# A change to a kernel

A Trainium2 kernel in raw Bass. Each change is traced through the code before it is run; then its result is given, and at the end why.

## The inputs

From the reference program:

~~~python
kernel_name = 'mk_adaln_attn_ffn_d1_seqx_r4_e64c4a'
~~~

The reference program's inputs, by name, type and shape:

~~~text
x: float32 [4, 512, 512]
fside_BxSxS_0: float32 [4, 512, 512]
cond_512: float32 [4, 128]
L0_cond_w: float32 [512]
L0_cond_u: float32 [512]
L0_attn_W_in: float32 [512, 512]
L0_attn_b_in: float32 [512]
L0_attn_W_decay: float32 [512, 512]
L0_attn_b_decay: float32 [512]
L0_attn_W_gate: float32 [512, 512]
L0_attn_b_gate: float32 [512]
L0_attn_W_out: float32 [512, 512]
L0_attn_b_out: float32 [512]
L0_attn_decay_bias: float32 [512]
L0_cond2_w: float32 [512]
L0_cond2_u: float32 [512]
L0_ffn_Wg: float32 [512, 8]
L0_ffn_w1: float32 [8, 512, 2048]
L0_ffn_w2: float32 [8, 2048, 512]
~~~

## The kernel

This version passes the check below. Parts that the changes do not touch are left out, as marked.

~~~python
from contextlib import ExitStack
import math
import concourse.bass as bass
from concourse import mybir
F32 = mybir.dt.float32
F32R = mybir.dt.float32r
BF16 = mybir.dt.bfloat16
I32 = mybir.dt.int32
U32 = mybir.dt.uint32
ALU = mybir.AluOpType
ACT = mybir.ActivationFunctionType
AX = mybir.AxisListType
P = 128
B, T, C = 4, 512, 512
CT = C // P
TT = T // P
NE, DFF, TOPK = 8, 2048, 2
CAP = math.ceil(1.25 * B * T * TOPK / NE)
# ... lines 19 to 27 left out
GATE_TILES = [(0, e) for e in range(CT)] + [(m, e) for e in range(CT) for m in (1, 2)]
IN_PSUM = 2
Z_COPIES = len(GATE_TILES) - IN_PSUM
def first_batch(b):
    return isinstance(b, int) and b == 0
def at_least(b, n):
    return not isinstance(b, int) or b >= n
class Steps:
    def __init__(self, eng, sem, base):
        self.eng, self.sem, self.base, self.n = eng, sem, base, 0
    def mark(self, ins):
        ins.then_inc(self.sem, 1)
        self.n += 1
    def wait(self):
        self.eng.wait_ge(self.sem, self.base + self.n)
    def do(self, ins):
        self.mark(ins)
        self.wait()
def build_program(nc, x, fside, cond, w1c, u1c, W_in, b_in, W_decay, b_decay, W_gate, b_gate,
# ... lines 47 to 49 left out
    with ExitStack() as ctx:
        def sb(name, shape, dt=F32):
            return ctx.enter_context(nc.sbuf_tensor(name, shape, dt))
# ... lines 53 to 55 left out
        with ExitStack() as early:
            cond_buffers = [early.enter_context(nc.sbuf_tensor(name, [P, 4, T], F32))
                            for name in ("spare", "k_and_exp_k", "euk", "eukv", "sums_even", "sums_odd")]
        with ExitStack() as early:
            gate_parts = [early.enter_context(nc.sbuf_tensor(name, [P, CT, C], F32R)) for name in (
# ... lines 61 to 67 left out
        with ExitStack() as phase:
            conditioning_and_routing(nc, phase, ident, counts, rows, cond_buffers, gate_parts, place0, load_sems,
# ... lines 70 to 74 left out
def load_chunk(sp, sem, raw1, raw2, w1, w2, e, c):
    hidden = slice(c * FC * P, (c + 1) * FC * P)
    sp.dma_start(raw1, w1[bass.ds(e, 1), :, hidden].rearrange("o (t p) f -> p (o t) f", p=P)).then_inc(sem, 16)
    sp.dma_start(raw2, w2[bass.ds(e, 1), hidden, :].rearrange("o (t p) n -> p (o t) n", p=P)).then_inc(sem, 16)
# ... lines 79 to 82 left out
def conditioning_and_routing(nc, ctx, ident, counts, rows, cond_buffers, gate_parts, place0, load_sems,
                             slots, out_rows, x, fside, cond, w1c, u1c,
                             W_in, b_in, W_decay, b_decay, W_gate, b_gate, W_out, b_out,
                             decay_bias, w2c, u2c, Wg, w1, w2):
    def sb(name, shape, dt=F32):
        return ctx.enter_context(nc.sbuf_tensor(name, shape, dt))
    def ps(name, shape, dt=F32):
        return ctx.enter_context(nc.psum_tensor(name, shape, dt))
    def sem(name):
        return ctx.enter_context(nc.semaphore(name))
    lower = sb("lower", [P, P], BF16)
    ones = sb("ones", [P, P], BF16)
    expert_no = sb("expert_no", [P, TT, NE])
    slot_base = sb("slot_base", [P, TT, NE])
    token_no = sb("token_no", [P, B * TT], U32)
    vec = sb("vec", [P, 9, CT])
    wm = sb("wm", [P, 4, CT, C])
    wg = sb("wg", [P, CT, NE])
    tf = sb("tf", [P, B])
    half_tf = sb("half_tf", [P, B])
    neg_scale = sb("neg_scale", [P, B])
    ew = sb("ew", [P, 2, CT])
    decay = sb("decay", [P, B * 2 * CT])
# ... lines 106 to 112 stand in the diff
    cap_k = sb("cap_k", [P, 1])
    bdec = sb("bdec", [P, CT])
    x_rows = rows[:, 0:TT, 0:C]
    f_rows = sb("f_rows", [P, TT, C])
    xT = sb("xT", [P, 2, CT, T])
    kT = cond_buffers[1][:, 0:2]
    ek = cond_buffers[1][:, 2:4]
    ekv = sb("ekv", [P, 2, T])
# ... lines 121 to 128 stand in the diff
    z_gate = sb("z_gate", [P, CT, T])
    x2_rows = sb("x2_rows", [P, TT, C])
    r2_rows = sb("r2_rows", [P, TT, ROW])
    logit = sb("logit", [P, TT, NE])
    top = sb("top", [P, TT, NE])
    top_i = sb("top_i", [P, TT, NE], U32)
    top_f = sb("top_f", [P, TT, NE])
    oh = sb("oh", [P, 2, TT, NE])
    sel = sb("sel", [P, TT, NE], BF16)
    carry = sb("carry", [P, NE], BF16)
    sel_sum = sb("sel_sum", [P, NE])
    pe_ = sb("prob", [P, TT, NE])
    psum_ = sb("prob_sum", [P, TT])
    slot_f = sb("slot_f", [P, TT, NE])
    slot_t = sb("slot_t", [P, TT, NE])
    dest_f = sb("dest_f", [P, 2, TT])
# ... lines 145 to 153 stand in the diff
    ps_pos = ps_small[:, 32:64].rearrange("p (i e) -> p i e", i=TT)
    ps_count = ps_small[:, 64:72]
    ps_decay = ps("ps_decay", [P, 512])[:, 0:B * 2 * CT]
    s_vec, s_w, s_f_in, s_x_in = sem("vec_in"), sem("w_in"), sem("f_in"), sem("x_in")
    s_init, s_x2_out, s_x2_free, s_disp = sem("slots_init"), sem("x2_out"), sem("x2_rows_free"), sem("dispatched")
    s_pool_setup, s_template, s_consts = sem("pool_setup"), sem("template"), sem("consts_ready")
    s_setup_v, s_setup_a = sem("setup_dve"), sem("setup_act")
    s_f_tp, s_x_tp, s_k, s_xT = sem("f_transposed"), sem("x_transposed"), sem("k_ready"), sem("xT_ready")
    s_ek, s_euk, s_ekv, s_eukv = sem("ek_ready"), sem("euk_ready"), sem("ekv_ready"), sem("eukv_ready")
# ... lines 163 to 169 stand in the diff
    s_rec_steps, s_y, s_wo, s_x2, s_sig2, s_r2 = (
        sem("recurrence_steps"), sem("y_ready"), sem("wout_done"), sem("x2_ready"), sem("sig2_ready"), sem("r2_ready"))
    s_to, s_ev_x2, s_ev_r2, s_logit = sem("rows_transposed"), sem("x2_rows_ready"), sem("r2_rows_ready"), sem("logits_done")
    s_route, s_shift, s_pexp, s_sel, s_pos, s_dest, s_count = (
        sem("route_steps"), sem("shift_ready"), sem("prob_exp"), sem("sel_ready"), sem("pos_done"), sem("dest_ready"), sem("count_done"))
    SETUP_MD2 = 17
    N_V = 9
    N_VEC = N_V + 1
    ROUTE_STEPS = 17 + 2 * TT
    vec_cond = z_gate[:, 0, :]
    vec_rows = z_gate[0:N_V * CT, 1, 0:P]
    block = ctx.enter_context(nc.Block())
# ... lines 182 to 188 stand in the diff
    @block.sync
    def _(sp):
        def load_f(b):
            sp.dma_start(f_rows[:], fside[bass.ds(b, 1)].rearrange("o (i p) c -> p (o i) c", p=P)).then_inc(s_f_in, 16)
        def load_x(b):
            sp.dma_start(x_rows, x[bass.ds(b, 1)].rearrange("o (i p) c -> p (o i) c", p=P)).then_inc(s_x_in, 16)
        def store(b):
            sp.wait_ge(s_ev_x2, TT * (b + 1))
            sp.dma_start(out_rows[bass.ds(b * T, T)].rearrange("(i p) c -> p i c", p=P), x2_rows[:]).then_inc(s_x2_out, 16)
            sp.wait_ge(s_x2_out, 16 * (b + 1))
            sp.sem_inc(s_x2_free, 1)
        def load_w(n):
            sp.dma_start(wm[:, n], (W_in, W_decay, W_gate, W_out)[n].rearrange("(t p) n -> p t n", p=P)).then_inc(s_w, 16)
        def clear_slots(first, last):
            for e in range(first, last):
                sp.dma_start(slots[e * CAP:(e + 1) * CAP, :].rearrange("(p i) c -> p i c", i=ST),
                             r2_rows[:, 0:1, :].to_broadcast([P, ST, ROW])).then_inc(s_init, 16)
        sp.sem_inc(s_x2_free, 1)
        sp.dma_start(vec_cond[:], cond.rearrange("b d -> (b d)").partition_broadcast(P)).then_inc(s_vec, 16)
        for n, vector in ((W1C, w1c), (W2C, w2c), (U1C, u1c), (U2C, u2c), (BIN, b_in), (BGATE, b_gate),
                          (BOUT, b_out), (BDEC, b_decay), (DBIAS, decay_bias)):
# ... lines 210 to 235 left out
        sp.wait_ge(s_mm, len(GATE_TILES) * B)
# ... lines 237 to 242 left out
        sp.wait_ge(s_f_in, 16 * (B + 1))
        sp.wait_ge(s_x2_out, 16 * B)
        sp.wait_ge(s_init, 16 * NE)
    @block.gpsimd
    def _(pool):
        g = nc.gpsimd
        setup = Steps(pool, s_pool_setup, 0)
        setup.mark(g.memset(ident[:], 0.0))
        setup.mark(g.memset(lower[:], 1.0))
        setup.do(g.memset(ones[:], 1.0))
        setup.mark(g.affine_select(out=ident[:], in_=ident[:], compare_op=ALU.not_equal, fill=1.0, base=0,
                                   pattern=[[-1, P]], channel_multiplier=1))
        setup.mark(g.affine_select(out=lower[:], in_=lower[:], compare_op=ALU.is_gt, fill=0.0, base=0,
                                   pattern=[[1, P]], channel_multiplier=-1))
        setup.mark(g.iota(expert_no[:], [[0, TT], [1, NE]], base=0, channel_multiplier=0,
                          allow_small_or_imprecise_dtypes=True))
        setup.mark(g.iota(slot_base[:], [[0, TT], [CAP, NE]], base=0, channel_multiplier=0,
                          allow_small_or_imprecise_dtypes=True))
        setup.mark(g.iota(token_no[:], [[P, B * TT]], base=0, channel_multiplier=1))
        g.memset(carry[:], 0.0).then_inc(s_consts, 1)
        def products(u, ct):
# ... lines 264 to 283 stand in the diff
                if s >= 1:
                    newton(b * CT + (s - 1), s - 1)
                if s < CT:
                    products(b * CT + (s + 1), (s + 1) % CT)
        def dispatch(b):
            pool.wait_ge(s_dest, b + 1)
            pool.wait_ge(s_init, 16 * NE)
            pool.wait_ge(s_disp, 16 * (1 + TT * TOPK * b))
            for i in range(TT):
                pool.wait_ge(s_ev_r2, TT * b + i + 1)
                pool.nop(nofuse=True)
                for k in range(TOPK):
                    pool.indirect_dma_start(
                        out=slots, out_offset=bass.IndirectOffsetOnAxis(ap=dest[:, k, i:i + 1], axis=0),
                        in_=r2_rows[:, i, :], in_offset=None, bounds_check=NE * CAP - 1, oob_is_err=False,
                    ).then_inc(s_disp, 16)
        products(0, 0)
        pool.wait_ge(s_template, 2)
        pool.dma_start(slots[0:CAP, :].rearrange("(p i) c -> p i c", i=ST),
                       r2_rows[:, 0:1, :].to_broadcast([P, ST, ROW])).then_inc(s_disp, 16)
        conditioning(0)
# ... lines 305 to 312 left out
    def _(pe):
        def transpose_f(b, ct):
            u = b * CT + ct
            if ct == 0:
                pe.wait_ge(s_f_in, 16 * (b + 1))
            if not (isinstance(u, int) and u == 0):
                pe.wait_ge(s_k, u)
            for i in range(TT):
                last = nc.tensor.transpose(ps_f[:, i * P:(i + 1) * P], f_rows[:, i, ct * P:(ct + 1) * P], ident[:])
            last.then_inc(s_f_tp, 1)
        def transpose_x(b, ct):
            if ct == 0:
                pe.wait_ge(s_x_in, 16 * (b + 1))
                if at_least(b, 2):
                    pe.wait_ge(s_ev_x2, TT * (b - 1))
            if not (first_batch(b) and ct == 0):
                pe.wait_ge(s_xT, b * CT + ct)
            for i in range(TT):
                last = nc.tensor.transpose(ps_x[:, i * P:(i + 1) * P], x_rows[:, i, ct * P:(ct + 1) * P], ident[:])
            last.then_inc(s_x_tp, 1)
        def gate(b, k):
# ... lines 334 to 356 stand in the diff
            for dt in range(CT):
                pe.wait_ge(s_y, CT * b + dt + 1)
                for e in range(CT):
                    if dt == 0 and e == 1:
                        pe.wait_ge(s_xT, CT * x_done)
                    if dt == 0 and e == 2:
                        pe.wait_ge(s_gates, CT * (b + 1))
                    last = nc.tensor.matmul(bank(e), wm[:, 3, dt, e * P:(e + 1) * P], z_gate[:, dt, :],
                                            start=(dt == 0), stop=(dt == CT - 1))
                    if dt == CT - 1:
                        last.then_inc(s_wo, 1)
        def x2_row(b, i):
            if i < 2:
                pe.wait_ge(s_x2, CT * (b + 1))
            else:
                pe.wait_ge(s_ev_x2, TT * b + i - 1)
            for ct in range(CT):
                last = nc.tensor.transpose(row_bank(i, 2)[:, ct * P:(ct + 1) * P], z_dec[:, ct, i * P:(i + 1) * P], ident[:])
            last.then_inc(s_to, 1)
        def r2_row(b, i, banks):
            if i < banks:
                pe.wait_ge(s_r2, b + 1)
# ... lines 379 to 381 left out
            for ct in range(CT):
                last = nc.tensor.transpose(row_bank(i, banks)[:, ct * P:(ct + 1) * P], sig[:, ct, i * P:(i + 1) * P], ident[:])
            last.then_inc(s_to, 1)
        def logits(b):
            pe.wait_ge(s_r2, b + 1)
            for i in range(TT):
                for ct in range(CT):
                    last = nc.tensor.matmul(ps_logit[:, i, :], sig[:, ct, i * P:(i + 1) * P], wg[:, ct, :],
# ... lines 390 to 423 left out
                    places(b - 2)
        pe.wait_ge(s_pool_setup, 8)
        pe.wait_ge(s_vec, 16 * N_VEC)
        nc.tensor.transpose(ps_small[:, 0:N_V * CT], vec_rows, ident[0:N_V * CT, 0:N_V * CT]).then_inc(s_vt, 1)
        transpose_f(0, 0)
        step(0, True, False, False)
        pe.wait_ge(s_consts, 2)
        pe.wait_ge(s_w, 16 * 5)
        step(1, True, True, False)
        with pe.Fori(2, B) as b:
            step(b, True, True, True)
        step(B, False, True, True)
        step(B + 1, False, False, True)
        pe.wait_ge(s_dest, B)
        nc.tensor.matmul(ps_count, ones[:], carry[:], start=True, stop=True).then_inc(s_count, 1)
    @block.scalar
    def _(act):
        a = nc.scalar
        def copy_f(b, ct):
            u = b * CT + ct
            act.wait_ge(s_f_tp, u + 1)
# ... lines 445 to 451 stand in the diff
            a.activation(kT[:, r], ps_f[:], ACT.Copy).then_inc(s_k, 1)
        def copy_x(b, ct):
            act.wait_ge(s_x_tp, b * CT + ct + 1)
            if ct == 0 and at_least(b, 2):
                act.wait_ge(s_x2, CT * (b - 1))
            act.nop(nofuse=True)
            a.activation(xT[:, bass.ds(b % 2, 1), ct, :], ps_x[:].rearrange("p (o t) -> p o t", o=1),
                         ACT.Copy).then_inc(s_xT, 1)
        def exps(b, ct):
            u, r = b * CT + ct, ct % 2
            act.wait_ge(s_k, u + 1)
            a.activation(ek[:, r], ek[:, r], ACT.Exp, scale=-1.0, bias=cap_k[:]).then_inc(s_ek, 1)
            for c in range(2):
                last = a.activation(euk[:, r, c], euk[:, r, c], ACT.Exp, scale=-1.0,
                                    bias=own_bias[:, col(b, c, ct)])
# ... lines 467 to 476 stand in the diff
                a.activation(recip0[:, c], recip0[:, c], ACT.Exp, scale=-1.0).then_inc(s_rec, 1)
        def gate_source(k):
            m, e = GATE_TILES[k]
            return (z_in, z_dec, z_gate)[m], (vec[:, BIN, e:e + 1], bdec[:, e:e + 1], vec[:, BGATE, e:e + 1])[m], e
        def gate_sum(b, k):
            if k == 0 and at_least(b, 1):
                act.wait_ge(s_wo, CT * b)
            if k == CT and at_least(b, 1):
                act.wait_ge(s_to, 2 * TT * (b - 1) + TT)
# ... lines 486 to 492 stand in the diff
        def gate_functions(b):
            act.wait_ge(s_z, Z_COPIES * (b + 1))
            for k in range(CT, len(GATE_TILES)):
                z, bias, e = gate_source(k)
                if k < Z_COPIES:
# ... lines 498 to 504 stand in the diff
            act.wait_ge(s_xT, CT * (b + 1))
            if at_least(b, 1):
                act.wait_ge(s_r1, b)
            if at_least(b, 2):
                act.wait_ge(s_to, 2 * TT * (b - 1))
            act.nop(nofuse=True)
            a.activation(sig[:], xT[:, bass.ds(b % 2, 1)].rearrange("p o c t -> p (o c) t"), ACT.Sigmoid).then_inc(s_sig1, 1)
        def sigmoid_x2(b, r1_done):
            act.wait_ge(s_x2, CT * (b + 1))
            act.wait_ge(s_r1, r1_done)
            a.activation(sig[:], z_dec[:], ACT.Sigmoid).then_inc(s_sig2, 1)
        def x2_row(b, i):
            if i == 0:
                act.wait_ge(s_x2_free, b + 1)
            act.wait_ge(s_to, 2 * TT * b + i + 1)
            a.activation(x2_rows[:, i], row_bank(i, 2)[:], ACT.Copy).then_inc(s_ev_x2, 1)
        def r2_row(b, i, banks):
            if i == 0:
                act.wait_ge(s_init, 16 * NE)
                act.wait_ge(s_disp, 16 * (1 + TT * TOPK * b))
            act.wait_ge(s_to, 2 * TT * b + TT + i + 1)
# ... lines 526 to 529 left out
        def step(b, cond, gates, tail):
# ... lines 531 to 543 left out
            if gates and not cond:
                act.wait_ge(s_ratio, 2 * B * CT)
                act.wait_ge(s_eukv, B * CT + 1)
                act.wait_ge(s_w, 16 * 5)
                act.wait_ge(s_r1, B)
                for n in range(3 * CT):
                    raw, high, _ = gate_piece(n)
                    a.activation(high, raw, ACT.Copy).then_inc(s_gh, 1)
# ... lines 552 to 598 left out
        setup = Steps(act, s_setup_a, 0)
        setup.do(a.activation(ew[:], vec[:, W1C:W2C + 1, :], ACT.Exp))
        setup.do(a.activation(ew[:], ew[:], ACT.Exp, scale=-1.0))
        act.wait_ge(s_setup_v, 5)
        setup.do(a.activation(tf[:], tf[:], ACT.Sigmoid))
# ... lines 604 to 606 left out
        setup.do(a.activation(own_bias[:, 0:B * 2 * CT], one_md2[:], ACT.Ln))
# ... lines 608 to 616 left out
        for raw, high, _, which in first_pieces(place0):
            a.activation(high, raw, ACT.Copy).then_inc(load_sems[2 + 2 * which], 1)
    @block.vector
    def _(dve):
        v = nc.vector
        d0 = lambda b, c, ct, n: ps_decay[:, col(b, c, ct)].to_broadcast([P, n])
        setup = Steps(dve, s_setup_v, 0)
        dve.wait_ge(s_vt, 1)
        setup.do(v.tensor_copy(vec[:].rearrange("p n t -> p (n t)"), ps_small[:, 0:N_V * CT]))
        setup.mark(v.memset(cap_k[:], CAPV))
        setup.mark(v.memset(own_bias[:, B * 2 * CT:], 0.0))
        setup.mark(v.tensor_scalar(cap_u[:], vec[:, U1C:U2C + 1], -1.0, CAPV, ALU.mult, ALU.add))
        dve.wait_ge(s_vec, 16 * N_VEC)
        setup.mark(v.tensor_reduce(tf[:], vec_cond.rearrange("p (b d) -> p b d", b=B), AX.X, ALU.add))
        setup.mark(v.tensor_tensor(bdec[:], vec[:, BDEC], vec[:, DBIAS], ALU.add))
        dve.wait_ge(s_setup_a, 3)
        setup.mark(v.tensor_scalar(half_tf[:], tf[:], 0.5, 0.5, ALU.mult, ALU.add))
        setup.mark(v.tensor_scalar(neg_scale[:], tf[:], 0.2, 0.8, ALU.mult, ALU.add))
        setup.wait()
        setup.mark(v.tensor_scalar(neg_scale[:], neg_scale[:], -1.0, None, ALU.mult))
        for b in range(B):
            setup.mark(v.tensor_scalar(decay[:, b * 2 * CT:(b + 1) * 2 * CT], ew[:].rearrange("p c t -> p (c t)"),
                                       half_tf[:, b:b + 1], None, ALU.mult))
        setup.wait()
        setup.mark(v.tensor_copy(ps_decay, decay[:]))
        setup.mark(v.tensor_scalar(one_m[:], decay[:], -1.0, 1.0, ALU.mult, ALU.add))
        setup.wait()
        setup.do(v.scalar_tensor_tensor(out=one_md2[:], in0=decay[:], scalar=1.0, in1=one_m[:], op0=ALU.add, op1=ALU.mult))
        setup.do(v.tensor_scalar(one_md2[:], one_md2[:], MD2_MIN, None, ALU.max))
# ... lines 646 to 654 stand in the diff
        dve.wait_ge(s_template, 1)
        v.memset(r2_rows[:, 0, C + NE:ROW].bitcast(U32), NO_TOKEN).then_inc(s_template, 1)
        def backward(b, ct):
            u, r = b * CT + ct, ct % 2
            dve.wait_ge(s_ekv, u + 1)
            if at_least(u, 2):
                dve.wait_ge(s_ratio, 2 * (u - 1))
            for c in range(2):
                v.tensor_tensor_scan(sums[r][:, c, 1, ::-1], d0(b, c, ct, T), ek[:, r, ::-1], 0.0, ALU.mult, ALU.add)
# ... lines 664 to 701 stand in the diff
            steps = Steps(dve, s_rec_steps, 2 * CT * b)
            for e in range(CT):
                dve.wait_ge(s_gates, CT * b + e + 1)
                steps.do(v.scalar_tensor_tensor(out=z_in[:, e], in0=z_dec[:, e], scalar=1.0, in1=z_in[:, e],
                                                op0=ALU.subtract, op1=ALU.mult))
                steps.do(v.tensor_tensor_scan(z_in[:, e], z_dec[:, e], z_in[:, e], 0.0, ALU.mult, ALU.subtract))
                v.tensor_tensor(z_gate[:, e], z_gate[:, e], z_in[:, e], ALU.mult).then_inc(s_y, 1)
        def residual(b):
            for e in range(CT):
                dve.wait_ge(s_wo, CT * b + e + 1)
                if e == 0:
                    dve.wait_ge(s_y, CT * (b + 1))
                v.scalar_tensor_tensor(out=z_dec[:, e:e + 1], in0=bank(e).rearrange("p (o t) -> p o t", o=1), scalar=vec[:, BOUT, e:e + 1],
# ... lines 715 to 721 stand in the diff
        def select(b, st):
            dve.wait_ge(s_logit, b + 1)
            st.do(v.tensor_copy(logit[:], ps_logit))
            dve.nop(nofuse=True)
            for i in range(TT):
                st.mark(v.max(top[:, i], logit[:, i]))
            st.wait()
            v.tensor_tensor(pe_[:], logit[:], bc(top[:, :, 0:1]), ALU.subtract).then_inc(s_shift, 1)
            for i in range(TT):
                st.mark(v.max_index(top_i[:, i], top[:, i], logit[:, i]))
            st.wait()
            st.do(v.tensor_copy(top_f[:], top_i[:]))
            for k in range(TOPK):
                st.mark(v.tensor_tensor(oh[:, k], expert_no[:], bc(top_f[:, :, k:k + 1]), ALU.is_equal))
            st.wait()
            v.tensor_tensor(sel[:], oh[:, 0], oh[:, 1], ALU.add).then_inc(s_sel, 1)
            dve.wait_ge(s_sel, b + 1)
            st.mark(v.tensor_reduce(sel_sum[:], sel[:].rearrange("p i e -> p e i"), AX.X, ALU.add))
        def place(b, st):
            dve.wait_ge(s_init, 16 * NE)
            dve.wait_ge(s_disp, 16 * (1 + TT * TOPK * b))
            st.mark(v.tensor_copy(r2_rows[:, :, C + NE:ROW].bitcast(U32),
                                  token_no[:, bass.ds(b * TT, TT)].rearrange("p (i o) -> p i o", o=1)))
            dve.wait_ge(s_pexp, b + 1)
            st.do(v.tensor_reduce(psum_[:], pe_[:], AX.X, ALU.add))
            st.do(v.reciprocal(psum_[:], psum_[:]))
            st.mark(v.tensor_tensor(r2_rows[:, :, C:C + NE], pe_[:], bc(psum_[:].rearrange("p (i o) -> p i o", o=1)), ALU.mult))
            dve.wait_ge(s_pos, b + 1)
            st.do(v.tensor_scalar(slot_t[:], ps_pos, float(CAP), float(NO_TOKEN), ALU.is_ge, ALU.mult))
            st.do(v.tensor_tensor(slot_f[:], ps_pos, slot_t[:], ALU.add))
            st.do(v.tensor_tensor(slot_f[:], slot_f[:], slot_base[:], ALU.add))
            for k in range(TOPK):
                st.do(v.tensor_tensor(slot_t[:], slot_f[:], oh[:, k], ALU.mult))
                st.do(v.tensor_reduce(dest_f[:, k], slot_t[:], AX.X, ALU.add))
            st.do(v.tensor_tensor(carry[:], carry[:], sel_sum[:], ALU.add))
            dve.wait_ge(s_disp, 16 * (1 + TT * TOPK * b))
            v.tensor_copy(dest[:], dest_f[:]).then_inc(s_dest, 1)
            assert st.n == ROUTE_STEPS, st.n
        dve.wait_ge(s_consts, 2)
        dve.wait_ge(s_pool_setup, 8)
        def step(b, cond, gates, tail):
            st = Steps(dve, s_route, ROUTE_STEPS * (b - 2)) if tail else None
            def gate_operands():
                for n in range(3 * CT):
                    raw, high, low = gate_piece(n)
                    dve.wait_ge(s_gh, n + 1)
                    v.tensor_tensor(low, raw, high.bitcast(F32), ALU.subtract).then_inc(s_gl, 1)
            for s in range(CT):
                if cond:
                    backward(b, s)
                if tail and s == 0:
                    residual(b - 2)
                    if gates and not cond:
                        gate_operands()
                if cond:
                    fold(b, s)
                if tail and s == 1:
                    second_out(b - 2)
# ... lines 780 to 794 stand in the diff
        step(1, True, True, False)
        with dve.Fori(2, B) as b:
            step(b, True, True, True)
        step(B, False, True, True)
        step(B + 1, False, False, True)
        dve.wait_ge(s_count, 1)
        v.tensor_scalar(counts[:], ps_count, 1.0, float(CAP), ALU.max, ALU.min).then_inc(s_count, 1)
        dve.wait_ge(s_count, 2)
        for n, (raw, high, low, which) in enumerate(first_pieces(place0)):
            dve.wait_ge(load_sems[2 + 2 * which], n + 1 if which == 0 else 1)
            v.tensor_tensor(low, raw, high.bitcast(F32), ALU.subtract).then_inc(load_sems[3 + 2 * which], 1)
def experts(nc, ctx, ident, counts, rows, place0, load_sems, slots, out_rows, w1, w2):
    def sb(name, shape, dt=F32):
        return ctx.enter_context(nc.sbuf_tensor(name, shape, dt))
    def ps(name, shape, dt=F32):
        return ctx.enter_context(nc.psum_tensor(name, shape, dt))
    def sem(name):
        return ctx.enter_context(nc.semaphore(name))
    raw1, raw2, w1h, w1l, w2h, w2l = place0
    xh, xl = sb("xh", [P, CT, CAP], F32R), sb("xl", [P, CT, CAP], F32R)
    next_xh, next_xl = sb("next_xh", [P, CT, CAP], F32R), sb("next_xl", [P, CT, CAP], F32R)
# ... lines 816 to 819 left out
    ps_h = ps("ps_h", [P, 2, 512])
    ps_t = ps("ps_t", [P, CT, P])
    ps_y = ps("ps_y", [P, ST, C])
    s_w, s_rows, s_wh1, s_wl1, s_wh2, s_wl2 = load_sems[:6]
    s_first_rows = load_sems[6:]
    s_next, s_next_gate, s_next_token = sem("next_rows_in"), sem("next_gate_ready"), sem("next_token_ready")
    s_tp, s_xh, s_xl = sem("rows_transposed2"), sem("x_high"), sem("x_low")
    s_h, s_hh, s_hl, s_f = sem("hidden_done"), sem("hidden_high"), sem("hidden_low"), sem("hidden_used")
    s_cur_h, s_cur_l = sem("x_high_current"), sem("x_low_current")
    s_ya, s_yv = sem("y_even"), sem("y_odd")
    s_gate, s_token, s_add = sem("gate_ready"), sem("token_ready"), sem("rows_added")
    s_y0, s_h0 = sem("y_cleared"), sem("hidden_cleared")
# ... lines 832 to 843 left out
    def _(sp):
# ... lines 845 to 850 left out
        def next_rows(e):
# ... lines 852 to 857 left out
            sp.dma_start(rows[:], slots[bass.ds(e * CAP + CAP, CAP)].rearrange("(i p) c -> p i c", p=P)).then_inc(s_next, 16)
# ... lines 859 to 872 left out
    def _(pool):
# ... lines 874 to 879 left out
        def expert(e, first):
            pool.wait_ge(s_next_token, e + 1)
            if not first:
# ... lines 883 to 893 left out
            for i in range(ST):
                pool.indirect_dma_start(
                    out=out_rows, out_offset=bass.IndirectOffsetOnAxis(ap=token[:, i:i + 1], axis=0),
                    in_=y[:, i, :], in_offset=None, bounds_check=B * T - 1, oob_is_err=False,
                    compute_op=ALU.add).then_inc(s_add, 16)
# ... lines 899 to 903 left out
    def _(pe):
# ... lines 905 to 915 left out
        def turn_one_of(e, q, first, last):
            if last == first + 1:
                turn(e, first)
                return
            middle = (first + last) // 2
            with pe.If(q < TURN_FROM + middle):
                turn_one_of(e, q, first, middle)
            with pe.Else():
                turn_one_of(e, q, middle, last)
        def up(hidden, j, n, first=False):
            wide = n > WIDE
            pe.wait_ge(s_wl1, hidden + 1)
            for k in range(2 if wide else 1):
                if wide:
                    pe.wait_ge(s_hl, 2 * hidden + (k + 1))
                else:
                    pe.wait_ge(s_hl, 2 * hidden + (2 if first else 0))
                bank, lo, hi = hidden_part(wide, j, k)
                hi = min(hi, n)
                o = ps_h[:, bank, 0:hi - lo]
# ... lines 936 to 940 left out
        def down(hidden, j, n, first=False, last=False):
            pe.wait_ge(s_wl2, hidden + 1)
            pe.wait_ge(s_hl, 2 * hidden + 4)
            for i in range(-(-n // P)):
                m = min(P, n - i * P)
                tok = slice(i * P, i * P + m)
                nc.tensor.matmul(ps_y[0:m, i, :], hh[:, j, tok], w2h[:, j], start=first, stop=False)
# ... lines 948 to 953 left out
        with pe.Fori(0, NE) as e:
            count = pe.value_load(counts[0:1, bass.ds(e, 1)], min_val=1, max_val=CAP)
            def body(n):
                pe.wait_ge(s_cur_h, e + 1)
                pe.wait_ge(s_cur_l, e + 1)
                up(e * FT, 0, n, first=True)
                with pe.Fori(0, FT // 2) as q:
                    at = e * FT + q * 2
                    up(at + 1, 1, n)
                    with pe.If(q < 1):
                        pe.wait_ge(s_ya, e + 1)
                        pe.wait_ge(s_yv, e + 1)
                        down(at, 0, n, first=True)
# ... lines 967 to 985 left out
    def by_width(eng, e, body):
        count = eng.value_load(counts[0:1, bass.ds(e, 1)], min_val=1, max_val=CAP)
# ... lines 988 to 991 left out
    def tile_no(i):
        return nc.s_assert_within(i, 0, ST - 1, skip_runtime_bounds_check_because=(
            "the branch around it is taken from the first tile's turn on"))
# ... lines 995 to 997 left out
    def _(act):
        a = nc.scalar
        def token_high(e, i):
            act.wait_ge(s_tp, ST * (e + 1) + i + 1)
            a.activation(next_xh[:, :, bass.ds(i * P, P)], ps_t[:], ACT.Copy).then_inc(s_xh, 1)
        def split(e, c, j):
# ... lines 1004 to 1006 left out
            a.activation(w1h[:, j % 2], raw1[:, bass.ds((c + j // 2) % 2, 1), :, (j + 2) % FC * P:((j + 2) % FC + 1) * P]
                         .rearrange("p o t q -> p (o t) q"), ACT.Copy).then_inc(s_wh1, 1)
            act.wait_ge(s_f, hidden + 2)
            a.activation(w2h[:, (j + 1) % 2], raw2[:, bass.ds((c + (j + 1) // FC) % 2, 1), (j + 1) % FC]
# ... lines 1011 to 1016 left out
        with act.Fori(0, NE) as e:
            def body(wide):
                with act.Fori(0, NC) as c:
                    for j in range(FC):
# ... lines 1021 to 1026 left out
                        for k in range(2 if wide else 1):
                            bank, lo, hi = hidden_part(wide, j % 2, k)
                            act.wait_ge(s_h, 2 * hidden + (k + 1 if wide else 2))
                            a.activation(hh[:, j % 2, lo:hi], ps_h[:, bank, 0:hi - lo], ACT.Relu).then_inc(s_hh, 1 if wide else 2)
# ... lines 1031 to 1044 left out
    def _(dve):
        v = nc.vector
        def token_low(e, i):
            dve.wait_ge(s_xh, ST * (e + 1) + i + 1)
            v.tensor_tensor(next_xl[:, :, bass.ds(i * P, P)], ps_t[:],
                            next_xh[:, :, bass.ds(i * P, P)].bitcast(F32), ALU.subtract).then_inc(s_xl, 1)
        def split(e, c, j):
            hidden = e * FT + c * FC + j
            dve.wait_ge(s_wh1, hidden + 3)
            v.tensor_tensor(w1l[:, j % 2], raw1[:, bass.ds((c + j // 2) % 2, 1), :, (j + 2) % FC * P:((j + 2) % FC + 1) * P]
                            .rearrange("p o t q -> p (o t) q"), w1h[:, j % 2].bitcast(F32), ALU.subtract).then_inc(s_wl1, 1)
            dve.wait_ge(s_wh2, hidden + 2)
            v.tensor_tensor(w2l[:, (j + 1) % 2], raw2[:, bass.ds((c + (j + 1) // FC) % 2, 1), (j + 1) % FC]
                            .rearrange("p o n -> p (o n)"), w2h[:, (j + 1) % 2].bitcast(F32), ALU.subtract).then_inc(s_wl2, 1)
# ... lines 1059 to 1065 left out
        for i in range(ST):
            dve.wait_ge(s_xh, i + 1)
            s = slice(i * P, (i + 1) * P)
            v.tensor_tensor(xl[:, :, s], first_turned(i), xh[:, :, s].bitcast(F32), ALU.subtract).then_inc(s_xl, 1)
# ... lines 1070 to 1072 left out
        with dve.Fori(0, NE) as e:
# ... lines 1074 to 1078 left out
            def body(wide):
                with dve.Fori(0, NC) as c:
                    for j in range(FC):
# ... lines 1082 to 1086 left out
                        for k in range(2 if wide else 1):
                            bank, lo, hi = hidden_part(wide, j % 2, k)
                            dve.wait_ge(s_hh, 2 * hidden + (k + 1 if wide else 2))
                            v.scalar_tensor_tensor(out=hl[:, j % 2, lo:hi], in0=ps_h[:, bank, 0:hi - lo], scalar=0.0,
                                                   in1=hh[:, j % 2, lo:hi].bitcast(F32), op0=ALU.max,
                                                   op1=ALU.subtract).then_inc(s_hl, 1 if wide else 2)
                        if j == FC - 1:
                            with dve.If(c > NC - 2):
# ... lines 1095 to 1098 left out
                                v.tensor_copy(next_gate[:], rows[:, :, bass.ds(e + (C + 1), 1)].rearrange("p i o -> p (i o)")).then_inc(s_next_gate, 1)
# ... lines 1100 to 1103 left out
                for i in range(1, ST if wide else ST - 1, 2):
                    last = v.tensor_scalar(y[:, i], ps_y[:, i, :], gate[:, i:i + 1], None, ALU.mult)
# ... lines 1106 to 1110 left out
def kernel(**inputs):
# ... lines 1112 to 1121 left out
    args.append(nc.dram_tensor("out_0_dram", (B, T, C), _mybir.dt.float32, kind="ExternalOutput").ap())
# ... lines 1123 to 1125 left out
~~~

## The check

Each version is built for the chip and then run in the instruction-level simulator with its race detector on. The run must end, and the outputs must be finite and agree with the reference within bounds. A version can fail by a data race, a semaphore race, a deadlock, NaN or inf, wrong values, a read of memory that it has not written, or a refusal by the build. The simulator fills memory that was never written with NaN and refuses most reads of bytes that still belong to an earlier tile.

## Change 1, to the kernel above

~~~diff
--- before.py
+++ after.py
@@ -106,7 +106,8 @@
     one_m = sb("one_m", [P, B * 2 * CT])
     one_md2 = sb("one_md2", [P, B * 2 * CT])
     inv_md2 = sb("inv_md2", [P, B * 2 * CT])
-    inv_pair = sb("inv_pair", [P, B * CT, 2, 1])
+    d_inv = sb("d_inv", [P, B * 2 * CT])
+    carry_in = sb("carry_in", [P, 2, 2])
     own_bias = sb("own_bias", [P, (B + 1) * 2 * CT])
     den_min = sb("den_min", [P, B * 2 * CT])
     cap_u = sb("cap_u", [P, 2, CT])
@@ -121,8 +122,8 @@
     euk, eukv = (cond_buffers[n][:].rearrange("p (r c) t -> p r c t", r=2) for n in (2, 3))
     sums = [cond_buffers[n][:].rearrange("p (c n) t -> p c n t", c=2) for n in (4, 5)]
     recip0 = sb("recip0", [P, 2, T])
-    r1T = sb("r1T", [P, 2, CT, T])
-    ratio2 = sb("ratio2", [P, 2, CT, T])
+    ratios = sb("ratios", [P, 2, 2, CT, T])
+    ratio_of = lambda b, c: ratios[:, bass.ds(b % 2, 1), c].rearrange("p o n t -> p (o n) t")
     sig = sb("sig", [P, CT, T])
     z_in = sb("z_in", [P, CT, T])
     z_dec = sb("z_dec", [P, CT, T])
@@ -145,9 +146,10 @@
     dest = sb("dest", [P, 2, TT], U32)
     ps_f = ps("ps_f", [P, T])
     ps_x = ps("ps_x", [P, T])
-    ps_mm = ps("ps_mm", [P, 3, T])
-    bank = lambda e: ps_x[:] if e == 1 else ps_mm[:, (0, None, 1, 2)[e], :]
+    ps_mm = ps("ps_mm", [P, 2, T])
+    ps_acc = ps("ps_acc", [P, T])
     ps_to = ps("ps_to", [P, C])
+    bank = lambda e: (ps_to[:], ps_x[:], ps_mm[:, 0, :], ps_mm[:, 1, :])[e]
     row_bank = lambda i, banks: (ps_to, ps_x)[i % banks]
     ps_small = ps("ps_small", [P, 512])
     ps_logit = ps_small[:, 0:32].rearrange("p (i e) -> p i e", i=TT)
@@ -163,7 +165,7 @@
     s_bwd, s_den, s_ln, s_rec, s_newton, s_ratio = (
         sem("bwd_done"), sem("den_ready"), sem("ln_ready"), sem("recip_ready"),
         sem("newton_ready"), sem("ratio_ready"))
-    s_own = sem("numerator_own_term")
+    s_num = sem("numerator_ready")
     s_gh, s_gl = sem("gate_operands_high"), sem("gate_operands_low")
     s_fold, s_vt = sem("fold_steps"), sem("vectors_transposed")
     s_sig1, s_r1, s_mm, s_z, s_gates = sem("sig1_ready"), sem("r1_ready"), sem("mm_done"), sem("z_ready"), sem("gates_ready")
@@ -182,7 +184,7 @@
     def gate_piece(n):
         which, dt = divmod(n, CT)
         high, low = gate_parts[2 * which:2 * which + 2]
-        raw = r1T[:, (B - 1) % 2, dt, :] if which == 0 else wm[:, which, dt, :]
+        raw = ratios[:, (B - 1) % 2, 0, dt, :] if which == 0 else wm[:, which, dt, :]
         return raw, high[:, dt], low[:, dt]
     def col(b, c, ct):
         return bass.ds(b * (2 * CT) + (c * CT + ct), 1)
@@ -264,20 +266,17 @@
             r = ct % 2
             pool.wait_ge(s_ek, u + 1)
             if not isinstance(u, int) or u >= 2:
-                pool.wait_ge(s_den, u - 1)
+                pool.wait_ge(s_num, 2 * (u - 1))
             g.tensor_tensor(ekv[:, r], ek[:, r], kT[:, r], ALU.mult).then_inc(s_ekv, 1)
             pool.wait_ge(s_euk, u + 1)
             g.tensor_tensor(eukv[:, r, 0], euk[:, r, 0], kT[:, r], ALU.mult)
             g.tensor_tensor(eukv[:, r, 1], euk[:, r, 1], kT[:, r], ALU.mult).then_inc(s_eukv, 1)
         def newton(u, ct):
             r = ct % 2
-            pool.wait_ge(s_den, u + 1)
-            pool.wait_ge(s_eukv, u + 1)
             for c in range(2):
-                g.tensor_tensor(sums[r][:, c, 0], sums[r][:, c, 0], eukv[:, r, c], ALU.add).then_inc(s_own, 1)
                 pool.wait_ge(s_rec, 2 * u + c + 1)
-                pool.wait_ge(s_own, 2 * u + c + 1)
                 g.tensor_tensor(sums[r][:, c, 1], sums[r][:, c, 1], recip0[:, c], ALU.mult)
+                pool.wait_ge(s_num, 2 * u + c + 1)
                 g.tensor_tensor(sums[r][:, c, 0], sums[r][:, c, 0], recip0[:, c], ALU.mult).then_inc(s_newton, 1)
         def conditioning(b):
             for s in range(CT + 1):
@@ -334,23 +333,23 @@
             m, e = GATE_TILES[k]
             if k == 0:
                 pe.wait_ge(s_r1, b + 1)
-            if k < 3 and at_least(b, 1):
-                pe.wait_ge(s_x2, CT * (b - 1) + (1, 3, 4)[k])
-            if k >= 3:
-                pe.wait_ge(s_z, Z_COPIES * b + k - 2)
+            if k < 2 and at_least(b, 1):
+                pe.wait_ge(s_x2, CT * (b - 1) + 3 + k)
+            if k >= 2:
+                pe.wait_ge(s_z, Z_COPIES * b + k - 1)
             if isinstance(b, int) and b == B - 1 and k >= CT:
                 pe.wait_ge(s_gl, 3 * CT)
                 high, low = gate_parts[2 * m], gate_parts[2 * m + 1]
                 column = slice(e * P, (e + 1) * P)
                 for dt in range(CT):
-                    nc.tensor.matmul(ps_mm[:, k % 3, :], high[:, dt, column], gate_parts[0][:, dt], start=(dt == 0), stop=False)
-                    nc.tensor.matmul(ps_mm[:, k % 3, :], high[:, dt, column], gate_parts[1][:, dt], start=False, stop=False)
-                    last = nc.tensor.matmul(ps_mm[:, k % 3, :], low[:, dt, column], gate_parts[0][:, dt], start=False, stop=(dt == CT - 1))
+                    nc.tensor.matmul(ps_mm[:, k % 2, :], high[:, dt, column], gate_parts[0][:, dt], start=(dt == 0), stop=False)
+                    nc.tensor.matmul(ps_mm[:, k % 2, :], high[:, dt, column], gate_parts[1][:, dt], start=False, stop=False)
+                    last = nc.tensor.matmul(ps_mm[:, k % 2, :], low[:, dt, column], gate_parts[0][:, dt], start=False, stop=(dt == CT - 1))
                 last.then_inc(s_mm, 1)
                 return
             for dt in range(CT):
-                last = nc.tensor.matmul(ps_mm[:, k % 3, :], wm[:, m, dt, e * P:(e + 1) * P],
-                                        r1T[:, bass.ds(b % 2, 1), dt, :].rearrange("p o t -> p (o t)"),
+                last = nc.tensor.matmul(ps_mm[:, k % 2, :], wm[:, m, dt, e * P:(e + 1) * P],
+                                        ratios[:, bass.ds(b % 2, 1), 0, dt, :].rearrange("p o t -> p (o t)"),
                                         start=(dt == 0), stop=(dt == CT - 1))
             last.then_inc(s_mm, 1)
         def project(b, x_done):
@@ -445,7 +444,7 @@
             r = ct % 2
             if at_least(u, 2):
                 act.wait_ge(s_eukv, u - 1)
-                act.wait_ge(s_den, u - 1)
+                act.wait_ge(s_num, 2 * (u - 1))
             a.activation(ek[:, r], ps_f[:], ACT.Relu, scale=-1.0, bias=cap_k[:])
             for c in range(2):
                 a.activation(euk[:, r, c], ps_f[:], ACT.Relu, scale=-1.0, bias=cap_u[:, c, ct:ct + 1])
@@ -467,10 +466,10 @@
             last.then_inc(s_euk, 1)
         def first_reciprocal(b, ct):
             u, r = b * CT + ct, ct % 2
-            act.wait_ge(s_den, u + 1)
             if not isinstance(b, int) or u >= 1:
                 act.wait_ge(s_newton, 2 * u)
             for c in range(2):
+                act.wait_ge(s_den, 2 * u + c + 1)
                 a.activation(recip0[:, c], sums[r][:, c, 1], ACT.Ln).then_inc(s_ln, 1)
             for c in range(2):
                 act.wait_ge(s_ln, 2 * u + c + 1)
@@ -486,7 +485,7 @@
                 act.wait_ge(s_sig2, b)
             z, bias, e = gate_source(k)
             act.wait_ge(s_mm, 12 * b + k + 1)
-            a.activation(z[:, e], ps_mm[:, k % 3, :], ACT.Identity, bias=bias).then_inc(s_z, 1)
+            a.activation(z[:, e], ps_mm[:, k % 2, :], ACT.Identity, bias=bias).then_inc(s_z, 1)
         def inputs(b):
             act.wait_ge(s_z, Z_COPIES * b + CT)
             a.activation(z_in[:], z_in[:], ACT.Silu)
@@ -498,7 +497,7 @@
                     last = a.activation(z[:, e], z[:, e], ACT.Sigmoid)
                 else:
                     act.wait_ge(s_mm, 12 * b + k + 1)
-                    last = a.activation(z[:, e], ps_mm[:, k % 3, :], ACT.Sigmoid, bias=bias)
+                    last = a.activation(z[:, e], ps_mm[:, k % 2, :], ACT.Sigmoid, bias=bias)
                 if GATE_TILES[k][0] == 2:
                     last.then_inc(s_gates, 1)
         def sigmoid_x(b):
@@ -646,9 +645,7 @@
         assert setup.n == SETUP_MD2, setup.n
         setup.do(v.reciprocal(inv_md2[:], one_md2[:]))
         setup.mark(v.tensor_scalar(den_min[:], inv_md2[:], DEN_MIN, None, ALU.mult))
-        for c in range(2):
-            setup.mark(v.tensor_copy(inv_pair[:, :, c].rearrange("p (b t) o -> p b (t o)", b=B),
-                                     inv_md2[:].rearrange("p (b c t) -> p b c t", b=B, c=2)[:, :, c]))
+        setup.mark(v.tensor_tensor(d_inv[:], inv_md2[:], decay[:], ALU.mult))
         dve.wait_ge(s_setup_a, 4)
         v.tensor_scalar(own_bias[:], own_bias[:], -1.0, CAPV, ALU.mult, ALU.add).then_inc(s_consts, 1)
         v.memset(r2_rows[:, 0], 0.0).then_inc(s_template, 1)
@@ -664,38 +661,39 @@
                 v.tensor_tensor_scan(sums[r][:, c, 0, ::-1], d0(b, c, ct, T), ekv[:, r, ::-1], 0.0, ALU.mult, ALU.add).then_inc(s_bwd, 1)
         def fold(b, ct):
             u, r = b * CT + ct, ct % 2
-            steps = Steps(dve, s_fold, 5 * u)
-            dve.wait_ge(s_bwd, 2 * u + 2)
-            first = sums[r][:, :, :, 0]
-            steps.do(v.tensor_tensor(first, first, inv_pair[:, bass.ds(b * CT + ct, 1)].rearrange("p b c o -> p (b c) o")
-                                     .to_broadcast([P, 2, 2]), ALU.mult))
+            steps = Steps(dve, s_fold, 8 * u)
             for c in range(2):
-                for n in (1, 0):
-                    s = sums[r][:, c, n]
-                    ins = v.tensor_tensor_scan(s[:, 1:T], d0(b, c, ct, T - 1), s[:, 1:T], s[:, 0:1], ALU.mult, ALU.add)
-                    if n == 1:
-                        steps.mark(ins)
-            steps.wait()
+                dve.wait_ge(s_bwd, 2 * u + c + 1)
+                steps.mark(v.tensor_scalar(carry_in[:, c], sums[r][:, c, :, 0], d_inv[:, col(b, c, ct)], None, ALU.mult))
             dve.wait_ge(s_euk, u + 1)
+            dve.wait_ge(s_eukv, u + 1)
             for c in range(2):
-                steps.mark(v.tensor_tensor(sums[r][:, c, 1], sums[r][:, c, 1], euk[:, r, c], ALU.add))
-            steps.wait()
-            for c in range(2):
-                last = v.tensor_scalar(sums[r][:, c, 1], sums[r][:, c, 1], den_min[:, col(b, c, ct)], None, ALU.max)
-            last.then_inc(s_den, 1)
-        def ratio(b, ct, c):
+                for n, own in ((1, euk), (0, eukv)):
+                    steps.wait()
+                    if n == 0:
+                        dve.wait_ge(s_den, 2 * u + c + 1)
+                    elif c == 1 or at_least(u, 1):
+                        dve.wait_ge(s_num, 2 * u + c)
+                    steps.do(v.tensor_tensor_scan(ps_acc[:], d0(b, c, ct, T), sums[r][:, c, n], carry_in[:, c, n:n + 1],
+                                                  ALU.mult, ALU.add))
+                    if n == 0:
+                        v.tensor_tensor(sums[r][:, c, n], ps_acc[:], own[:, r, c], ALU.add).then_inc(s_num, 1)
+                    else:
+                        steps.do(v.tensor_tensor(ps_acc[:], ps_acc[:], own[:, r, c], ALU.add))
+                        v.tensor_scalar(sums[r][:, c, n], ps_acc[:], den_min[:, col(b, c, ct)], None, ALU.max).then_inc(s_den, 1)
+        def ratio(b, ct, cs):
             u, r = b * CT + ct, ct % 2
-            dve.wait_ge(s_newton, 2 * u + c + 1)
+            dve.wait_ge(s_newton, 2 * u + cs.stop)
             if ct == 0 and at_least(b, 2):
-                dve.wait_ge(*((s_mm, 12 * (b - 1)) if c == 0 else (s_r2, b - 1)))
-            v.scalar_tensor_tensor(out=(r1T, ratio2)[c][:, bass.ds(b % 2, 1), ct, :],
-                                   in0=sums[r][:, c, 1].rearrange("p (o t) -> p o t", o=1), scalar=2.0,
-                                   in1=sums[r][:, c, 0].rearrange("p (o t) -> p o t", o=1),
-                                   op0=ALU.subtract, op1=ALU.mult).then_inc(s_ratio, 1)
+                dve.wait_ge(s_mm, 12 * (b - 1))
+                dve.wait_ge(s_r2, b - 1)
+            v.scalar_tensor_tensor(out=ratios[:, bass.ds(b % 2, 1), cs, ct, :].rearrange("p o c t -> p (o c) t"),
+                                   in0=sums[r][:, cs, 1], scalar=2.0, in1=sums[r][:, cs, 0],
+                                   op0=ALU.subtract, op1=ALU.mult).then_inc(s_ratio, cs.stop - cs.start)
         def first_out(b):
             dve.wait_ge(s_sig1, b + 1)
             dve.wait_ge(s_ratio, 2 * CT * (b + 1) - 1)
-            r1 = r1T[:, bass.ds(b % 2, 1)].rearrange("p o c t -> p (o c) t")
+            r1 = ratio_of(b, 0)
             v.scalar_tensor_tensor(out=r1, in0=r1, scalar=neg_scale[:, bass.ds(b, 1)], in1=sig[:],
                                    op0=ALU.mult, op1=ALU.mult).then_inc(s_r1, 1)
         def recurrence(b):
@@ -715,7 +713,7 @@
                                        in1=xT[:, bass.ds(b % 2, 1), e, :], op0=ALU.add, op1=ALU.add).then_inc(s_x2, 1)
         def second_out(b):
             dve.wait_ge(s_sig2, b + 1)
-            v.scalar_tensor_tensor(out=sig[:], in0=ratio2[:, bass.ds(b % 2, 1)].rearrange("p o c t -> p (o c) t"),
+            v.scalar_tensor_tensor(out=sig[:], in0=ratio_of(b, 1),
                                    scalar=neg_scale[:, bass.ds(b, 1)], in1=sig[:],
                                    op0=ALU.mult, op1=ALU.mult).then_inc(s_r2, 1)
         bc = lambda ap: ap.to_broadcast([P, TT, NE])
@@ -780,15 +778,14 @@
                 if tail and s == 2:
                     select(b - 2, st)
                 if cond and s >= 1:
-                    ratio(b, s - 1, 0)
-                    ratio(b, s - 1, 1)
+                    ratio(b, s - 1, slice(0, 2))
             if cond:
-                ratio(b, CT - 1, 0)
+                ratio(b, CT - 1, slice(0, 1))
             if gates:
                 recurrence(b - 1)
             if cond:
                 first_out(b)
-                ratio(b, CT - 1, 1)
+                ratio(b, CT - 1, slice(1, 2))
             if tail:
                 place(b - 2, st)
         step(0, True, False, False)
~~~

### Trace

1. The diff, hunk by hunk.
- Setup buffers: `inv_pair` (128 B per partition) becomes `d_inv` (128 B) plus `carry_in` (16 B).
- `r1T` and `ratio2` become one `ratios` `[P, 2, 2, CT, T]`, with the same bytes.
- PSUM: `ps_mm` goes from 3 banks to 2, `ps_acc` is new, and `bank(e)` becomes ps_to, ps_x, mm0, mm1.
- `s_own` becomes `s_num`; `gate_piece` reads `ratios`.
- Pool: the own-term add leaves `newton`; waits move to `s_num`.
- PE: `gate` uses `k % 2` and new counts.
- ACT: `copy_f`, `first_reciprocal` and the `ps_mm` reads.
- DVE: setup of `d_inv`, and `fold`, `ratio`, `first_out`, `second_out` and the step loop.

2. PSUM space. Now: ps_f 1, ps_x 1, ps_mm 2, ps_acc 1, ps_to 1, ps_small 1, ps_decay 1, total 8. Before it was 1+1+3+1+1+1 = 8. `ps_acc` is 512 fp32, exactly one bank. The SBUF tensors' own bytes grow by 16 B in all.

3. Is the new fold the same arithmetic? The old one set G[0] = B[0]·inv and scanned from 1. The new one scans from 0 with initial value B[0]·d·inv, so G[0] = B[0](1 + d²·inv). With inv = 1/(1−d²) that is B[0]·inv. Where `MD2_MIN` clamps, the two differ by a relative amount of at most about MD2_MIN. The order of n agrees: `carry_in[:, c]` takes `sums[r][:, c, :, 0]`, and `carry_in[:, c, n:n + 1]` is used with `sums[r][:, c, n]`. The own terms match: n = 1 with euk, n = 0 with eukv. Values hold.

4. Operand legality. The scan has data0 in PSUM (`ps_decay`), data1 in SBUF and a pointer initial in SBUF, with output fp32 PSUM. The add has `ps_acc` and `own` in SBUF. The PSUM page of the Trainium skill allows one tensor input from PSUM per VectorE instruction and 4-byte writes; each instruction keeps to that. Only DVE touches the `ps_acc` bank.

5. Step count of `fold`. Two `mark`s for the carries; per c, n = 1 does a scan and an add (2) and n = 0 a scan (1): 2 + 2·3 = 8, matching base `8 * u`. For u = 0 the waits are 2, 3, 4, then 5 and so on; for u = 1 the base is 8.

6. Ordering inside `fold`, one `ps_acc` serving four uses. For u = 0, c = 0, n = 1: `steps.wait()` at 2 covers both carries; scan, wait; add, wait; the max into sums increments `s_den` to 1. n = 0: `dve.wait_ge(s_den, 2 * u + c + 1)` = 1, so the reader of `ps_acc` has finished before the scan overwrites it. The add increments `s_num` to 1. c = 1, n = 1 waits `s_num` 1. At u = 1, c = 0 the wait is `s_num` 2. Each is met by an earlier DVE instruction. `carry_in` is rewritten in the next fold only after every scan reading it was waited for by `do`.

7. `d_inv` before its first read. `setup.do(v.reciprocal(inv_md2...))` completes first; `decay` is older still. `d_inv` is marked and not itself waited, but `own_bias` follows on DVE and increments `s_consts`, and `dve.wait_ge(s_consts, 2)` precedes the first step. ACT's printed wait on `s_setup_v` is 5, and `SETUP_MD2` is asserted before the removed marks, so dropping one mark moves neither.

8. Pool. `newton(u)` waits `s_rec` 2u+c+1; ACT reached that after `s_den` 2u+c+1, so `sums[c,1]` is written and read before Pool multiplies it. The `sums[c,0]` multiply waits `s_num` 2u+c+1. `products(2)` waits `s_num` 2, fold(0) entire, before rewriting ekv and eukv of slot 0; `products(16)` waits 30, fold(14). DVE now reads eukv, and `dve.wait_ge(s_eukv, u + 1)` covers that.

9. Does that wait close a cycle? `backward(u)` already needs `s_ekv` from the first half of `products(u)`; the second half adds only `s_euk`, which the old fold also awaited. `products(u)` needs fold(u−2) and stands after newton(u−2), both earlier. No cycle here. ACT's `copy_f(u)` waits `s_num` 2(u−1), again fold(u−2), as `s_den` u−1 did before.

10. `s_den` now counts 2 per u. `first_reciprocal` waits 2u+1 and 2u+2. No other printed waiter remains on the old scale.

11. `ratio`. Per batch the increments are 2, 2, 2, 1, 1 = 8. After `slice(0, 1)` the count is 8b+7, what `first_out` awaits (`2 * CT * (b + 1) - 1`). `backward(2)` waits 2, given by ratio(0); `backward(5)` waits 8, given by the final `slice(1, 2)`. At ct = 0, b ≥ 2, it waits `s_r2` b−1; `second_out(b - 2)` stands earlier in the same s = 1 iteration, so this is no self-block. `s_mm` 12(b−1) means the gates of b−2 have read the slot. The merge "p (o c) t" always has o of size 1.

12. `gate_parts` occupy the places of the `cond_buffers`. ACT's overwrite waits `s_ratio` 32, `s_eukv` 17 and `s_r1` 4. The new DVE reads of euk and eukv precede the last ratio on DVE, so 32 covers them.

13. `gate` with two banks. Tile k reuses tile k−2's bank; `s_z` ≥ 10b+k−1 means copies 0..k−2 are done. k = 2 waits 1, k = 11 waits 10. Tiles 10 and 11 are read in `gate_functions` from mm0 and mm1. `project` writes mm0 at e = 2 after `s_gates` 4(b+1), raised by tile 11's sigmoid, which follows tile 10's on ACT. For the next batch, k = 0 waits `s_x2` 4(b−1)+3 (residual e = 2 has read mm0) and k = 1 waits +4. Both are right.

14. Can two banks deadlock where three did not? PE now blocks at tile 2 of a batch until ACT copies tile 0. If the PE step issued tiles 0 to 2 ahead of a transpose that ACT awaits before `gate_sum(b, 0)`, it would stop. That interleaving lies in lines 390 to 423, 531 to 543 and 552 to 598, which are left out. No printed line shows such an order.

15. `project` e = 0 now writes `ps_to`, with only `pe.wait_ge(s_y, CT * b + dt + 1)` ahead. Could ACT still be copying a row of batch b−1 out of it? The chain is `s_y` ← recurrence ← `s_gates` ← ACT `gate_functions(b)`. ScalarE is strict FIFO by the Trainium skill's TensorE page, so it closes if ACT's row copies stand before `gate_functions`; that order is in the left-out step. The other direction closes in print: `x2_row(b, 0)` waits `s_x2` CT(b+1), after residual has read `ps_to`. An `r2_row(b-1)` placed after `project(b)` would spoil the sums, but its place is left out too.

16. Weighing. Every printed count, bank and alias closes. The riskiest new access is `project`'s write of `ps_to`, closed by the `s_y` wait through `s_gates` provided ACT's copies come first; next is the two-bank rotation, closed by `pe.wait_ge(s_z, Z_COPIES * b + k - 1)`. What remains is a hidden-order risk of a race or a deadlock; the forecast is a pass.

Verdict before the run: it passes the check (chance of passing: 75 in 100).

### Result

The version passed the check. It also gave the right result on a Trainium2 chip.

## Why change 1 passed

A near version failed with a data race:

~~~text
RaceCondition: Single-core race (core 0)
WRITE(ps_acc) without proper synchronization with prior op READ(ps_acc) which is DVE instruction #32, but this WRITE is only synchronized with DVE instructions through #31.
Prior Instruction I-2017 : DVE TensorScalarPtr wait:S[fold_steps]>=4 out=[dt.float32@sums_even_set+512:[[2048, 128], [1, 512]]] in=[dt.float32@ps_acc_set:[[512, 128], [1, 512]], dt.float32@den_min_set:[[32, 128], [1, 1]]] op0=AluOpType.max reverse0=False op1=AluOpType.bypass reverse1=False apply_transpose=False is_tensor_scalar_addr=False is_scalar_tensor_tensor=False is_tensor_tensor_scan=False negate_second_output=False  update:S[den_ready]++1
[cut]
~~~

From that version to this one:

~~~diff
--- before.py
+++ after.py
@@ -671,4 +671,8 @@
                 for n, own in ((1, euk), (0, eukv)):
                     steps.wait()
+                    if n == 0:
+                        dve.wait_ge(s_den, 2 * u + c + 1)
+                    elif c == 1 or at_least(u, 1):
+                        dve.wait_ge(s_num, 2 * u + c)
                     steps.do(v.tensor_tensor_scan(ps_acc[:], d0(b, c, ct, T), sums[r][:, c, n], carry_in[:, c, n:n + 1],
                                                   ALU.mult, ALU.add))
~~~

The weakest place is `ps_acc`: one PSUM bank carries four scan results per `fold`, one for each `c` and `n`. The reader that finishes each use is not a `steps` instruction. For `n == 1` it is the `tensor_scalar` with `ALU.max`, which increments only `s_den`; for `n == 0` it is the add that increments only `s_num`. Within one `fold` no `steps` instruction stands between that reader and the next scan, so there `steps.wait()` does not cover it.

The added lines do. Before an `n == 0` scan, `dve.wait_ge(s_den, 2 * u + c + 1)` waits for that max. Before an `n == 1` scan, `dve.wait_ge(s_num, 2 * u + c)` waits for the previous add; the very first scan of all has no earlier reader.

The near version lacks just these four lines. Its message names the pair's first half: a DVE `TensorScalarPtr` with `max`, reading `ps_acc`, waiting `S[fold_steps]>=4` and updating `den_ready`. That is u = 0, c = 0, n = 1. The unsynchronised write is then likely the `n == 0` scan, synchronised only through instruction #31.

The rule is the message's: a write needs synchronisation with the earlier read, even between two Vector compute instructions. The Trainium skill's VectorE page measures stale read-after-write between two Vector instructions with no semaphore, not this write-after-read. The near version on a chip: not run.

The trace in hindsight. Step 6 decided it: it asked about one `ps_acc` serving four uses and closed each with the `s_den` or `s_num` wait, the very lines the near version lacks. Its numbers recount: `s_den` 1, `s_num` 1 and 2. 

Step 14 (`ps_mm` rotation) and step 15 (`ps_to` in `project`) rested on left-out orders; the pass shows no deadlock or race there in the simulator. The last step named those two as the riskiest and left out `ps_acc`, where the near version failed.

To carry over. When a change reuses one PSUM scratch bank for several Vector results in turn, check that each overwrite has ahead of it an explicit drain or a wait on a semaphore that its last reader, or a later Vector compute instruction, increments, since a step counter last incremented before the reader does not cover it.
